# A change to a kernel

A Trainium2 kernel in raw Bass. Each change is traced through the code before it is run; then its result is given, and at the end why.

## The inputs

From the reference program:

~~~python
kernel_name = 'mk_gnn_resnorm_d4_gnn_r32_b39a66'
~~~

The reference program's inputs, by name, type and shape:

~~~text
x: float32 [3125, 256]
src: int32 [53125]
dst: int32 [53125]
edge_attr_8: float32 [53125, 8]
edge_weight: float32 [53125]
L0_gnn_W: float32 [4, 64, 256]
L0_gnn_attn: float32 [4, 128]
L1_gnn_W_in: float32 [256, 256]
L1_gnn_b_in: float32 [256]
L1_gnn_W1: float32 [3, 256, 256]
L1_gnn_b1: float32 [3, 256]
L1_gnn_g1: float32 [3, 256]
L1_gnn_be1: float32 [3, 256]
L1_gnn_W2: float32 [3, 256, 256]
L1_gnn_b2: float32 [3, 256]
L1_gnn_g_out: float32 [3, 256]
L1_gnn_b_out: float32 [3, 256]
L2_gnn_W: float32 [256, 256]
L2_gnn_b: float32 [256]
L3_gnn_W: float32 [256, 256]
L3_gnn_b: float32 [256]
~~~

## The kernel

This version passes the check below. Parts that the changes do not touch are left out, as marked.

~~~python
import concourse.bass as bass
from concourse import mybir
from contextlib import ExitStack, contextmanager
F32 = mybir.dt.float32
I32 = mybir.dt.int32
U32 = mybir.dt.uint32
ALU = mybir.AluOpType
ACT = mybir.ActivationFunctionType
AX = mybir.AxisListType
P = 128
N = 3125
E = 53125
D = 256
H, OUT = 4, 64
# ... lines 15 to 17 left out
NPAD = NT * P
LAST = N - (NT - 1) * P
EC = -(-E // P)
EFULL = E // EC
ETAIL = E - EFULL * EC
# ... lines 23 to 32 stand in the diff
REC = 4
HW = OUT + 1
ZW = H * HW
ZR = ZW + H
AW = ZW + 1
NEG = -1.0e30
SLOPE = 0.01
# ... lines 40 to 42 left out
DEN_EPS = 1e-9
NCOL = 512
CHUNKS = [(c, min(NCOL, NPAD - c)) for c in range(0, NPAD, NCOL)]
# ... lines 46 to 51 stand in the diff
        self.engine, self.sem, self.n = engine, sem, 0
    def __call__(self, instruction):
        instruction.then_inc(self.sem, 1)
        self.n += 1
    def wait(self):
        self.engine.wait_ge(self.sem, self.n)
    def step(self, instruction):
        self(instruction)
        self.wait()
def build(nc, A):
    stages = []
    @contextmanager
    def stage(*names):
        stages.append(names)
        sems = [nc.alloc_semaphore(f"{n}_{len(stages)}") for n in names]
        with nc.Block() as block:
            yield sems, block
        nc.clear_and_free_semaphores(sems)
# ... lines 70 to 77 stand in the diff
        def rows(t):
            return t.rearrange("(t p) f -> p t f", p=P)
        ident = sb("ident", [P, P])
        iota = sb("iota", [P, P])
        x = sb("x", [P, NT, D])
        acc = sb("acc", [P, NT + 1, AW])
        list_dst = sb("edges_by_dst", [P, BLOCKS, REC])
        list_src = sb("edges_by_src", [P, BLOCKS, REC])
        tile_dst = sb("tile_of_group_dst", [P, GROUPS], I32)
        tile_src = sb("tile_of_group_src", [P, GROUPS], I32)
        dst_score = sb("dst_score", [P, NT + 1, H])
        dinv = sb("dinv", [P, NT])
        stats = sb("node_stats", [P, NT, 6])
        meanvar = sb("node_meanvar", [P, NT, 2])
        rstd = sb("node_rstd", [P, NT])
# ... lines 93 to 98 stand in the diff
            weight = sb("weight", [P, EC], F32, pre)
            tile_f = sb("tile_f", [P, EC], F32, pre)
            part = sb("part", [P, EC], I32, pre)
# ... lines 102 to 107 left out
            groups_f = sb("groups_f", [P, NT], F32, pre)
            group_end = sb("group_end", [P, NT], F32, pre)
            offset = sb("offset", [P, NT + 1], F32, pre)
# ... lines 111 to 119 stand in the diff
            pos_stage = sb("pos_stage", [P, 2, SU], U32, pre)
            attr = sb("attr", [125, EA], F32, pre)
            attr_sum = sb("attr_sum", [P, 1], F32, pre)
# ... lines 123 to 125 left out
            ) as ((s_cleared, s_edges, s_const, s_pool, s_chain, s_counted, s_summed, s_read,
                   s_filled, s_x, s_attr, s_attr_sum, s_attr_all), block):
                sums = [ps.enter_context(nc.psum_tensor(f"sums{i}", [P, 2, 32], F32)) for i in range(2)]
                attr_all = ps.enter_context(nc.psum_tensor("attr_all", [P, 1], F32))
                @block.sync
                def _(sp):
                    sp.wait_ge(s_cleared, 1)
                    for name, to in (("dst", key_dst), ("src", key_src), ("edge_weight", weight)):
                        sp.dma_start(to[0:EFULL, :], A[name][0:EFULL * EC].rearrange("(p c) -> p c", c=EC)).then_inc(s_edges, 16)
# ... lines 135 to 159 left out
                def _(dve):
# ... lines 161 to 180 left out
                    def place(n, key, other, rec, pos, tile_of_group):
# ... lines 182 to 195 left out
                        ahead, total = sums[n][:, 0, 0:NT + 1], sums[n][:, 1, 0:NT]
# ... lines 197 to 208 left out
                        for t in range(NT + 1):
# ... lines 210 to 213 left out
                            if t < NT:
                                last(nc.vector.scalar_tensor_tensor(tile_g[:, :], group_id[:, :], group_end[:, t:t + 1],
                                                                    tile_g[:, :], ALU.is_ge, ALU.add))
# ... lines 217 to 223 stand in the diff
                    dve.wait_ge(s_attr_all, 1)
                    last.step(nc.vector.tensor_scalar(zero_mean[:, :], attr_all[:, :], 1.0 / (8 * E), 0.0, ALU.mult, ALU.mult))
                @block.tensor
                def _(pe):
                    pe.wait_ge(s_const, 2)
                    for n in range(2):
                        pe.wait_ge(s_counted, n + 1)
                        nc.tensor.matmul(sums[n][:, 0, 0:NT + 1], before[:, :], count[:, :], start=True, stop=True)
                        nc.tensor.matmul(sums[n][:, 1, 0:NT + 1], every[:, :], count[:, :],
# ... lines 233 to 239 stand in the diff
                    def _(dve):
                        def copy(col, h):
                            nc.vector.tensor_scalar(rec_stage[:, h, :, :], rec[:, bass.ds(col, SU), :], 1.0, None, ALU.mult).then_inc(s_staged, 1)
                            nc.vector.tensor_scalar(pos_stage[:, h, :], pos[:, bass.ds(col, SU)], 1.0, None, ALU.mult).then_inc(s_staged, 1)
                        for h in range(2):
                            copy(h * SU, h)
                        with dve.Fori(1, SITER) as it:
                            for h in range(2):
                                dve.wait_ge(s_scat[h], it * (16 * SU))
                                copy(it * (2 * SU) + h * SU, h)
                    @block.gpsimd
                    def _(pool):
                        with pool.Fori(0, SITER) as it:
                            for h in range(2):
                                pool.wait_ge(s_staged, it * 4 + 2 * h + 2)
                                pool.sem_inc(s_seen, 1)
                                for j in range(SU):
                                    pool.indirect_dma_start(to, bass.IndirectOffsetOnAxis(ap=pos_stage[:, h, j:j + 1], axis=0),
                                                            rec_stage[:, h, j, :], None).then_inc(s_scat[h], 16)
                        for h in range(2):
                            pool.wait_ge(s_scat[h], SITER * 16 * SU)
# ... lines 261 to 269 stand in the diff
        def layer_norm(dve, last, act_sem, sqrt_sem):
            for t in range(NT):
                last(nc.vector.bn_stats(stats[:, t, :], x[:, t, :]))
            last.wait()
            for t in range(NT):
                last(nc.vector.bn_aggr(meanvar[:, t, :], stats[:, t, :]))
            last.wait()
            dve.sem_inc(act_sem, 1)
# ... lines 278 to 282 left out
            last.wait()
# ... lines 284 to 297 left out
                def _(act):
                    for n, (k, t0, nt) in enumerate(units):
                        act.wait_ge(s_turned, n + 1)
                        nc.scalar.activation(xT[:, k, t0 * P:(t0 + nt) * P], turned[n % 4][:, 0:nt * P],
                                             ACT.Copy).then_inc(s_copied, 1)
        def project(tag, loads, width, finish, table, table_width):
            with ExitStack() as ps, stage("s_w", "s_prod", "s_fin", "s_stored") as ((s_w, s_prod, s_fin, s_stored), block):
# ... lines 305 to 326 left out
                def _(dve):
                    if loads:
                        dve.wait_ge(s_w, 16 * len(loads))
                    for t in range(NT):
# ... lines 331 to 396 stand in the diff
        def h0_rows(t, prod):
            if t is None:
# ... lines 399 to 423 left out
        with stage("s_out") as ((s_out,), block):
            @block.sync
            def _(sp):
# ... lines 427 to 439 stand in the diff
        def _(dve):
            nc.vector.memset(acc[:, :, :], 0.0).then_inc(s_clear, 1)
            dve.wait_ge(s_clear, 1)
def residual_norm(nc, stage, v, tag, acc, how):
    x, brow, dinv, rstd, meanvar, eps, big = (v[n] for n in ("x", "brow", "dinv", "rstd", "meanvar", "eps", "big"))
    A = v["A"]
    with stage("s_chain", "s_bias", "s_var", "s_std", "s_pre", "s_tanh") as ((s_chain, s_bias, s_var, s_std, s_pre, s_tanh), block):
        bias = {"unit": "L2_gnn_b", "tanh": "L3_gnn_b", None: None}[how]
        @block.sync
        def _(sp):
            if bias:
                sp.dma_start(brow[:, :], A[bias].rearrange("(a n) -> a n", a=1).broadcast_to([P, D])).then_inc(s_bias, 16)
                sp.wait_ge(s_bias, 16)
# ... lines 453 to 502 left out
def layer_mlp(nc, A, stage, v):
    l, xT, hT, acc, column, ident, sb, rows, node_d = (
# ... lines 505 to 519 left out
                def _(sp):
                    for k in range(KC):
                        sp.dma_start(w[m][:, k, 0:D], weights[m][l, k * P:(k + 1) * P, :]).then_inc(s_w, 16)
                    for i in range(3):
                        for k in range(KC):
                            sp.dma_start(column[:, 3 * m + i, k:k + 1],
                                         A[vectors[3 * m + i]][l, k * P:(k + 1) * P].rearrange("(p a) -> p a", a=1)).then_inc(s_vec, 16)
# ... lines 527 to 581 left out
            def _(act):
                for n, (t0, nt) in enumerate(units):
                    act.wait_ge(s_turned, n + 1)
                    nc.scalar.activation(acc[:, t0:t0 + nt, 0:D], turned[n % 4][:, 0:nt, :], ACT.Copy).then_inc(s_copied, 1)
            @block.sync
            def _(sp):
                if l < LAYERS - 1:
                    for t0 in range(0, NT, 5):
                        sp.wait_ge(s_copied, (t0 + 5 + 1) // 2)
                        sp.dma_start(rows(node_d)[:, t0:t0 + 5, :], acc[:, t0:t0 + 5, 0:D]).then_inc(s_stored, 16)
                    sp.wait_ge(s_stored, 16 * (NT // 5))
def attention(nc, A, stage, v):
    sb, rows, z_d, x, xT, big, acc, ident, iota, w_sb, w2_sb, gathered, select, slot_node, dst_score = (
        v[n] for n in ("sb", "rows", "z_d", "x", "xT", "big", "acc", "ident", "iota", "w_sb", "w2_sb", "gathered",
                       "select", "slot_node", "dst_score"))
    edges, tile_of_group, dinv = v["list_dst"], v["tile_dst"], v["dinv"]
    with ExitStack() as own:
        a_diag = sb("a_diag", [P, KC, 2 * H], F32, own)
        with ExitStack() as ps, stage("s_zero", "s_load", "s_prod", "s_x") as ((s_zero, s_load, s_prod, s_x), block):
# ... lines 601 to 603 left out
            def _(sp):
# ... lines 605 to 610 left out
                for h in range(H):
                    at = (h * OUT) % P
# ... lines 613 to 618 left out
            def _(dve):
                nc.vector.memset(a_diag[:, :, :], 0.0).then_inc(s_zero, 1)
                nc.vector.memset(xT[:, :, N:NPAD], 0.0).then_inc(s_zero, 1)
                nc.vector.memset(acc[:, :, :], 0.0)
                dve.wait_ge(s_prod, 1)
                nc.vector.tensor_copy(heads[:, :, :, OUT], score_w[:, :, 0:H])
                nc.vector.tensor_copy(w_sb[:, :, ZW:ZR], score_w[:, :, H:2 * H]).then_inc(s_x, 1)
                dve.wait_ge(s_x, 1)
            @block.tensor
            def _(pe):
                pe.wait_ge(s_load, 16 * (3 * KC + 2 * H))
                for m in range(KC):
                    for k in range(KC):
                        last = nc.tensor.matmul(score_w[:, m, :], w2_sb[:, k, m * P:(m + 1) * P], a_diag[:, k, :],
                                                start=k == 0, stop=k == KC - 1)
                last.then_inc(s_prod, 1)
# ... lines 635 to 637 left out
            return nc.vector.tensor_copy(big[:, t, 0:ZR], prod[:, 0:ZR])
        v["project"]("z", [], ZR, z_rows, z_d, ZW)
# ... lines 640 to 794 stand in the diff
            def _(act):
                act.wait_ge(s_deg, 1)
                nc.scalar.activation(dinv[:, :], dinv[:, :], ACT.Sqrt).then_inc(s_root, 1)
                act.wait_ge(s_var, 1)
                nc.scalar.activation(v["rstd"][:, :], v["meanvar"][:, :, 1], ACT.Sqrt, bias=v["eps"][:, 0:1]).then_inc(s_std, 1)
            @block.vector
            def _(dve):
                last = Chain(dve, s_chain)
                last.step(nc.vector.tensor_scalar(dinv[:, :], acc[:, 0:NT, ZW], 1.0, None, ALU.add))
                dve.sem_inc(s_deg, 1)
                sums = acc[:, 0:NT, 0:ZW].rearrange("p t (q o) -> p t q o", q=H)
# ... lines 806 to 838 left out
~~~

## The check

Each version is built for the chip and then run in the instruction-level simulator with its race detector on. The run must end, and the outputs must be finite and agree with the reference within bounds. A version can fail by a data race, a semaphore race, a deadlock, NaN or inf, wrong values, a read of memory that it has not written, or a refusal by the build. The simulator fills memory that was never written with NaN and refuses most reads of bytes that still belong to an earlier tile.

## Change 1, to the kernel above

~~~diff
--- before.py
+++ after.py
@@ -23,10 +23,13 @@
 GROUP = 256
 BPG = GROUP // P
 GROUPS = (E + NT * (GROUP - 1)) // GROUP
-GPC = 4
+GPC = 2
 BPC = GPC * BPG
-ITER = GROUPS // (2 * GPC)
-assert GROUPS == ITER * 2 * GPC
+RING = 4
+GPI = RING * GPC
+BPI = GPI * BPG
+ITER = GROUPS // GPI
+assert GROUPS == ITER * GPI
 BLOCKS = GROUPS * BPG
 SLOTS = GROUPS * GROUP
 TRASH = NT
@@ -46,6 +49,10 @@
 SU = 8
 SITER = EC // (2 * SU)
 assert SITER * 2 * SU == EC
+SG = 4
+SB = SG * RING
+SPAIRS = EC // (2 * SB)
+assert SPAIRS * 2 * SB == EC and 2 * SPAIRS < ITER
 EA = E * 8 // 125
 class Chain:
     def __init__(self, engine, sem):
@@ -70,8 +77,9 @@
         nc.all_engine_barrier()
     dram = {n: nc.dram_tensor(n, s, F32).ap() for n, s in (
         ("list_by_dst", [SLOTS + EC, REC]), ("list_by_src", [SLOTS + EC, REC]),
-        ("z_table", [NPAD, ZW]), ("node_table", [NPAD, D]))}
-    list_dst_d, list_src_d, z_d, node_d = (dram[n] for n in ("list_by_dst", "list_by_src", "z_table", "node_table"))
+        ("z_table", [NPAD, ZW]), ("node_table", [NPAD, D]), ("spare", [P, REC]))}
+    list_dst_d, list_src_d, z_d, node_d, spare_d = (
+        dram[n] for n in ("list_by_dst", "list_by_src", "z_table", "node_table", "spare"))
     with ExitStack() as outer:
         def sb(name, shape, dt=F32, where=outer):
             return where.enter_context(nc.sbuf_tensor(name, shape, dt))
@@ -93,6 +101,8 @@
         zero_mean = sb("zero_times_mean", [P, 1])
         eps = sb("eps", [P, 1])
         brow = sb("bias_row", [P, D])
+        rec_src = sb("rec_src", [P, EC, REC])
+        pos_src = sb("pos_src", [P, EC], U32)
         with ExitStack() as pre:
             key_dst = sb("key_dst", [P, EC], I32, pre)
             key_src = sb("key_src", [P, EC], I32, pre)
@@ -111,9 +121,8 @@
             group_id = sb("group_id", [P, GROUPS], F32, pre)
             tile_g = sb("tile_g", [P, GROUPS], F32, pre)
             rec_dst = sb("rec_dst", [P, EC, REC], F32, pre)
-            rec_src = sb("rec_src", [P, EC, REC], F32, pre)
             pos_dst = sb("pos_dst", [P, EC], F32, pre)
-            pos_src = sb("pos_src", [P, EC], F32, pre)
+            pos_src_f = sb("pos_src_f", [P, EC], F32, pre)
             before = sb("before", [P, P], F32, pre)
             every = sb("every", [P, P], F32, pre)
             rec_stage = sb("rec_stage", [P, 2, SU, REC], F32, pre)
@@ -217,7 +226,8 @@
                         last.wait()
                         last(nc.vector.tensor_copy(tile_of_group[:, :], tile_g[:, :]))
                     place(0, key_dst, key_src, rec_dst, pos_dst, tile_dst)
-                    place(1, key_src, key_dst, rec_src, pos_src, tile_src)
+                    place(1, key_src, key_dst, rec_src, pos_src_f, tile_src)
+                    last.step(nc.vector.tensor_copy(pos_src[:, :], pos_src_f[:, :]))
                     dve.wait_ge(s_attr, 16)
                     last.step(nc.vector.reduce_sum(attr_sum[0:125, :], attr[:, :], AX.X))
                     dve.sem_inc(s_attr_sum, 1)
@@ -233,7 +243,7 @@
                                          start=True, stop=True).then_inc(s_summed, 1)
                     pe.wait_ge(s_attr_sum, 1)
                     nc.tensor.matmul(attr_all[:, :], every[:, :], attr_sum[:, :], start=True, stop=True).then_inc(s_attr_all, 1)
-            for rec, pos, to in ((rec_dst, pos_dst, list_dst_d), (rec_src, pos_src, list_src_d)):
+            for rec, pos, to in ((rec_dst, pos_dst, list_dst_d),):
                 with stage("s_staged", "s_scat0", "s_scat1", "s_seen") as ((s_staged, s_scat0, s_scat1, s_seen), block):
                     s_scat = (s_scat0, s_scat1)
                     @block.vector
@@ -261,9 +271,9 @@
         big = sb("big", [P, NT + 1, ZR])
         xT = sb("xT", [P, KC, NPAD])
         hT = big[:, :, :].rearrange("p t f -> p (t f)")[:, 0:KC * NPAD].rearrange("p (k n) -> p k n", k=KC)
-        gathered = sb("gathered", [P, 2, BPC, AW])
-        select = sb("select", [P, 2, BPC, P])
-        slot_node = sb("slot_node", [P, 2, BPC], U32)
+        gathered = sb("gathered", [P, RING, BPC, AW])
+        select = sb("select", [P, RING, BPC, P])
+        slot_node = sb("slot_node", [P, RING, BPC], U32)
         w_sb = sb("w_sb", [P, KC, ZR])
         w2_sb = sb("w2_sb", [P, KC, D])
         column = sb("column", [P, 8, KC])
@@ -331,66 +341,71 @@
                         dve.wait_ge(s_prod, t + 1)
                         finish(t, prod[t % 4]).then_inc(s_fin, 1)
         def aggregate(tag, edges, tile_of_group, weighted):
-            with ExitStack() as ps, stage("s_index", "s_seen", "s_gath0", "s_gath1", "s_select", "s_sum", "s_added") as (
-                    (s_index, s_seen, s_gath0, s_gath1, s_select, s_sum, s_added), block):
-                s_gath = (s_gath0, s_gath1)
-                total = [ps.enter_context(nc.psum_tensor(f"total{i}_{tag}", [P, 512], F32)) for i in range(GPC)]
+            with ExitStack() as ps, stage("s_index", "s_seen", "s_gath0", "s_gath1", "s_gath2", "s_gath3", "s_select",
+                                          "s_sum", "s_added") as (
+                    (s_index, s_seen, *s_gath, s_select, s_sum, s_added), block):
+                total = [ps.enter_context(nc.psum_tensor(f"total{i}_{tag}", [P, 512], F32)) for i in range(GPI)]
                 @block.scalar
                 def _(act):
                     with act.Fori(0, ITER) as it:
-                        for h in range(2):
-                            act.wait_ge(s_sum, it * (2 * GPC) + (h + 1) * GPC)
-                            nc.scalar.activation(slot_node[:, h, :], edges[:, bass.ds(it * (2 * BPC) + h * BPC, BPC), 0],
+                        for r in range(RING):
+                            act.wait_ge(s_sum, it * GPI + (r + 1) * GPC)
+                            nc.scalar.activation(slot_node[:, r, :], edges[:, bass.ds(it * BPI + r * BPC, BPC), 0],
                                                  ACT.Copy).then_inc(s_index, 1)
                 @block.gpsimd
                 def _(pool):
                     with pool.Fori(0, ITER) as it:
-                        for h in range(2):
-                            pool.wait_ge(s_index, it * 2 + h + 1)
+                        for r in range(RING):
+                            pool.wait_ge(s_index, it * RING + (r + 1))
                             pool.sem_inc(s_seen, 1)
                             for j in range(BPC):
-                                pool.indirect_dma_start(gathered[:, h, j, 0:D], None, node_d,
-                                                        bass.IndirectOffsetOnAxis(ap=slot_node[:, h, j:j + 1], axis=0)
-                                                        ).then_inc(s_gath[h], 16)
+                                pool.indirect_dma_start(gathered[:, r, j, 0:D], None, node_d,
+                                                        bass.IndirectOffsetOnAxis(ap=slot_node[:, r, j:j + 1], axis=0)
+                                                        ).then_inc(s_gath[r], 16)
                 @block.tensor
                 def _(pe):
-                    pe.sem_inc(s_sum, 2 * GPC)
+                    pe.sem_inc(s_sum, GPI)
                     with pe.Fori(0, ITER) as it:
-                        for h in range(2):
-                            pe.wait_ge(s_gath[h], it * (16 * BPC) + 16 * BPC)
-                            pe.wait_ge(s_select, it * (2 * BPC) + (h + 1) * BPC)
-                            for g in range(GPC):
-                                pe.wait_ge(s_added, it * (2 * GPC) + h * GPC + g + 1)
+                        for r in range(RING):
+                            pe.wait_ge(s_gath[r], it * (16 * BPC) + 16 * BPC)
+                            pe.wait_ge(s_select, it * BPI + (r + 1) * BPC)
+                            for g in range(r * GPC, (r + 1) * GPC):
+                                pe.wait_ge(s_added, it * GPI + (g + 1))
                                 for b in range(BPG):
-                                    j = g * BPG + b
-                                    last = nc.tensor.matmul(total[g][:, 0:D], select[:, h, j, :], gathered[:, h, j, 0:D],
+                                    j = (g - r * GPC) * BPG + b
+                                    last = nc.tensor.matmul(total[g][:, 0:D], select[:, r, j, :], gathered[:, r, j, 0:D],
                                                             start=b == 0, stop=b == BPG - 1)
                                 last.then_inc(s_sum, 1)
                 @block.vector
                 def _(dve):
-                    dve.sem_inc(s_added, GPC)
+                    def one_hots(it, r):
+                        dve.wait_ge(s_sum, it * GPI + (r + 1) * GPC)
+                        for j in range(BPC):
+                            at = edges[:, bass.ds(it * BPI + (r * BPC + j), 1), :]
+                            if weighted:
+                                one = nc.vector.tensor_scalar(select[:, r, j, :], iota[:, :], at[:, 0, 1:2], at[:, 0, 2:3],
+                                                              ALU.is_equal, ALU.mult)
+                            else:
+                                one = nc.vector.tensor_scalar(select[:, r, j, :], iota[:, :], at[:, 0, 1:2], None, ALU.is_equal)
+                            one.then_inc(s_select, 1)
+                    def add(it, r):
+                        for g in range(r * GPC, (r + 1) * GPC):
+                            group = it * GPI + g
+                            t = dve.value_load(tile_of_group[0:1, bass.ds(group, 1)], min_val=0, max_val=TRASH)
+                            dve.wait_ge(s_sum, group + (GPI + 1))
+                            dve.wait_ge(s_added, group + GPI)
+                            nc.vector.tensor_tensor(acc[:, bass.ds(t, 1), 0:D], total[g][:, 0:D],
+                                                    acc[:, bass.ds(t, 1), 0:D], ALU.add).then_inc(s_added, 1)
+                    dve.sem_inc(s_added, GPI)
                     with dve.Fori(0, ITER) as it:
-                        for h in range(2):
-                            dve.wait_ge(s_sum, it * (2 * GPC) + (h + 1) * GPC)
-                            for j in range(BPC):
-                                block_ = it * (2 * BPC) + (h * BPC + j)
-                                if weighted:
-                                    one = nc.vector.tensor_scalar(select[:, h, j, :], iota[:, :],
-                                                                  edges[:, bass.ds(block_, 1), 1],
-                                                                  edges[:, bass.ds(block_, 1), 2], ALU.is_equal, ALU.mult)
-                                else:
-                                    one = nc.vector.tensor_scalar(select[:, h, j, :], iota[:, :],
-                                                                  edges[:, bass.ds(block_, 1), 1], None, ALU.is_equal)
-                                one.then_inc(s_select, 1)
-                            for g in range(GPC):
-                                group = it * (2 * GPC) + (h * GPC + g)
-                                t = dve.value_load(tile_of_group[0:1, bass.ds(group, 1)], min_val=0, max_val=TRASH)
-                                dve.wait_ge(s_sum, group + (2 * GPC + 1))
-                                dve.wait_ge(s_added, group + GPC)
-                                nc.vector.tensor_tensor(acc[:, bass.ds(t, 1), 0:D], total[g][:, 0:D],
-                                                        acc[:, bass.ds(t, 1), 0:D], ALU.add).then_inc(s_added, 1)
-        reload_lists(nc, stage, list_dst, list_src, list_dst_d, list_src_d)
+                        for r in range(RING):
+                            one_hots(it, r)
+                            if r:
+                                add(it, r - 1)
+                        add(it, RING - 1)
+        reload_list(nc, stage, list_dst, list_dst_d)
         attention(nc, A, stage, locals())
+        reload_list(nc, stage, list_src, list_src_d)
         to_feature_major(x, "h0")
         bias_load = lambda name: (brow[:, :], A[name].rearrange("(a n) -> a n", a=1).broadcast_to([P, D]))
         load_w = lambda to, w: [(to[:, k, 0:D], w[k * P:(k + 1) * P, :]) for k in range(KC)]
@@ -427,13 +442,12 @@
                 sp.dma_start(A["out"][0:(NT - 1) * P, :].rearrange("(t p) f -> p t f", p=P), x[:, 0:NT - 1, :]).then_inc(s_out, 16)
                 sp.dma_start(A["out"][(NT - 1) * P:N, :], x[0:LAST, NT - 1, :]).then_inc(s_out, 16)
                 sp.wait_ge(s_out, 32)
-def reload_lists(nc, stage, list_dst, list_src, list_dst_d, list_src_d):
-    with stage("s_lists") as ((s_lists,), block):
+def reload_list(nc, stage, to, of):
+    with stage("s_list") as ((s_list,), block):
         @block.sync
         def _(sp):
-            for to, of in ((list_dst, list_dst_d), (list_src, list_src_d)):
-                sp.dma_start(to[:, :, :], of[0:SLOTS, :].rearrange("(b p) w -> p b w", p=P)).then_inc(s_lists, 16)
-            sp.wait_ge(s_lists, 32)
+            sp.dma_start(to[:, :, :], of[0:SLOTS, :].rearrange("(b p) w -> p b w", p=P)).then_inc(s_list, 16)
+            sp.wait_ge(s_list, 16)
 def clear(nc, stage, acc):
     with stage("s_clear") as ((s_clear,), block):
         @block.vector
@@ -640,155 +654,260 @@
         top = sb("top", [P, NT + 1, H], F32, own)
         peak = sb("peak", [P, NT + 1, H], F32, own)
         masked = sb("masked", [P, H, GROUP], F32, own)
-        miss = sb("miss", [P, GROUP], F32, own)
+        miss = sb("miss", [P, 2, GROUP], F32, own)
+        rec_stage = sb("rec_stage_src", [P, 2, SB, REC], F32, own)
+        pos_stage = sb("pos_stage_src", [P, 2, SB], U32, own)
+        zero_rec = sb("zero_rec", [P, REC], F32, own)
+        slot_number = sb("slot_number", [P, 1], U32, own)
+        rec_src, pos_src, spare_d = v["rec_src"], v["pos_src"], v["spare_d"]
         select_t = sb("select_t", [P, GROUP], F32, own)
         block_top = sb("block_top", [P, H], F32, own)
         node_side = sb("node_side", [P, 2 * H], F32, own)
         raised = sb("raised", [P, H], F32, own)
-        keep = sb("keep", [P, H], F32, own)
+        keep = sb("keep", [P, 2, H], F32, own)
         logit = sb("logit", [P, BPG, H], F32, own)
         logit2 = sb("logit2", [P, BPG, H], F32, own)
         with stage("s_init") as ((s_init,), block):
+            @block.gpsimd
+            def _(pool):
+                nc.gpsimd.iota(slot_number[:, :], [[1, 1]], 0, channel_multiplier=1)
             @block.vector
             def _(dve):
                 nc.vector.memset(top[:, :, :], NEG)
+                nc.vector.memset(zero_rec[:, :], 0.0)
                 nc.vector.memset(peak[:, :, :], NEG * SLOPE)
                 nc.vector.memset(gathered[:, :, :, ZW:AW], 1.0)
                 nc.vector.tensor_copy(dst_score[:, 0:NT, :], big[:, 0:NT, ZW:ZR]).then_inc(s_init, 1)
                 dve.wait_ge(s_init, 1)
-        names = ("s_index", "s_seen", "s_gath0", "s_gath1", "s_hot", "s_miss", "s_masked", "s_turned", "s_top", "s_chain",
-                 "s_nodes", "s_keep", "s_seln", "s_side", "s_logit", "s_exp", "s_row", "s_sum", "s_added")
+        names = ("s_index", "s_seen", "s_gath0", "s_gath1", "s_gath2", "s_gath3", "s_hot", "s_miss", "s_masked", "s_hot_t",
+                 "s_masked_t", "s_chain", "s_nodes", "s_keep", "s_select_t", "s_side", "s_logit", "s_exp", "s_row",
+                 "s_sum", "s_scaled", "s_added", "s_stage0", "s_stage1", "s_scat0", "s_scat1")
         with ExitStack() as ps, stage(*names) as (
-                (s_index, s_seen, s_gath0, s_gath1, s_hot, s_miss, s_masked, s_turned, s_top, s_chain,
-                 s_nodes, s_keep, s_seln, s_side, s_logit, s_exp, s_row, s_sum, s_added), block):
-            s_gath = (s_gath0, s_gath1)
+                (s_index, s_seen, s_gath0, s_gath1, s_gath2, s_gath3, s_hot, s_miss, s_masked, s_hot_t,
+                 s_masked_t, s_chain, s_nodes, s_keep, s_select_t, s_side, s_logit, s_exp, s_row,
+                 s_sum, s_scaled, s_added, s_stage0, s_stage1, s_scat0, s_scat1), block):
+            s_gath, s_stage, s_scat = (s_gath0, s_gath1, s_gath2, s_gath3), (s_stage0, s_stage1), (s_scat0, s_scat1)
             masked_t = ps.enter_context(nc.psum_tensor("masked_t", [P, H, GROUP], F32))
-            hot_t = ps.enter_context(nc.psum_tensor("hot_t", [P, GROUP], F32))
+            hot_t = ps.enter_context(nc.psum_tensor("hot_t", [P, 512], F32))
             side = ps.enter_context(nc.psum_tensor("side", [P, BPG, 2 * H], F32))
-            total = ps.enter_context(nc.psum_tensor("total", [P, 512], F32))
+            total = [ps.enter_context(nc.psum_tensor(f"total{i}", [P, 512], F32)) for i in range(2)]
+            def wait(engine, sem, value):
+                if not isinstance(value, int) or value > 0:
+                    engine.wait_ge(sem, value)
+            def place_of(g):
+                g = g % GPI
+                return g // GPC, (g % GPC) * BPG
+            def turns(engine, body):
+                body(0, first=True, last=False)
+                with engine.Fori(1, ITER - 1) as it:
+                    body(it, first=False, last=False)
+                body(ITER - 1, first=False, last=True)
+            @block.sync
+            def _(sp):
+                with sp.Fori(0, SPAIRS) as i:
+                    for h in range(2):
+                        sp.wait_ge(s_scat[h], i * (16 * SB) + 16)
+                        col = i * (2 * SB) + h * SB
+                        sp.dma_start(rec_stage[:, h, :, :], rec_src[:, bass.ds(col, SB), :]).then_inc(s_stage[h], 16)
+                        sp.dma_start(pos_stage[:, h, :], pos_src[:, bass.ds(col, SB)]).then_inc(s_stage[h], 16)
             @block.gpsimd
             def _(pool):
-                with pool.Fori(0, ITER) as it:
-                    for h in range(2):
-                        pool.wait_ge(s_index, it * 2 + h + 1)
+                def turn(it, h, pair):
+                    for r in range(RING):
+                        pool.wait_ge(s_index, it * RING + (r + 1))
                         pool.sem_inc(s_seen, 1)
                         for j in range(BPC):
-                            pool.indirect_dma_start(gathered[:, h, j, 0:ZW], None, z_d,
-                                                    bass.IndirectOffsetOnAxis(ap=slot_node[:, h, j:j + 1], axis=0)
-                                                    ).then_inc(s_gath[h], 16)
+                            pool.indirect_dma_start(gathered[:, r, j, 0:ZW], None, z_d,
+                                                    bass.IndirectOffsetOnAxis(ap=slot_node[:, r, j:j + 1], axis=0)
+                                                    ).then_inc(s_gath[r], 16)
+                        if pair is not None:
+                            if r == 0:
+                                pool.wait_ge(s_stage[h], pair * 32 + 32)
+                                pool.sem_inc(s_seen, 1)
+                            for j in range(r * SG, (r + 1) * SG):
+                                pool.indirect_dma_start(
+                                    v["list_src_d"], bass.IndirectOffsetOnAxis(ap=pos_stage[:, h, j:j + 1], axis=0),
+                                    rec_stage[:, h, j, :], None).then_inc(s_scat[h], 16)
+                for h in range(2):
+                    pool.indirect_dma_start(
+                        spare_d, bass.IndirectOffsetOnAxis(ap=slot_number[:, 0:1], axis=0),
+                        zero_rec[:, :], None).then_inc(s_scat[h], 16)
+                turn(0, 0, None)
+                with pool.Fori(0, SPAIRS) as pair:
+                    for h in range(2):
+                        turn(pair * 2 + (h + 1), h, pair)
+                for it in range(2 * SPAIRS + 1, ITER):
+                    turn(it, 0, None)
+                for h in range(2):
+                    pool.wait_ge(s_scat[h], 16 * SB * SPAIRS + 16)
             @block.scalar
             def _(act):
-                with act.Fori(0, ITER) as it:
-                    for h in range(2):
-                        act.wait_ge(s_sum, it * (2 * GPC) + (h + 1) * GPC)
-                        nc.scalar.activation(slot_node[:, h, :], edges[:, bass.ds(it * (2 * BPC) + h * BPC, BPC), 0],
-                                             ACT.Copy).then_inc(s_index, 1)
-                        act.wait_ge(s_gath[h], it * (16 * BPC) + 16 * BPC)
-                        for g in range(GPC):
-                            n = it * (2 * GPC) + (h * GPC + g)
-                            act.wait_ge(s_miss, n + 1)
-                            act.wait_ge(s_sum, n + 2 * GPC)
-                            for b in range(BPG):
-                                for q in range(H):
-                                    ins = nc.scalar.activation(
-                                        masked[:, q, b * P:(b + 1) * P], miss[:, b * P:(b + 1) * P], ACT.Identity,
-                                        bias=gathered[:, h, g * BPG + b, q * HW + OUT:q * HW + HW])
-                            ins.then_inc(s_masked, 1)
-                            act.wait_ge(s_turned, n * 2 + 1)
-                            nc.scalar.activation(select_t[:, :], hot_t[:, :], ACT.Copy).then_inc(s_seln, 1)
-                            act.wait_ge(s_nodes, n + 1)
-                            nc.scalar.activation(keep[:, :], raised[:, :], ACT.Exp).then_inc(s_keep, 1)
-                            act.wait_ge(s_logit, n + 1)
-                            nc.scalar.activation(
-                                gathered[:, h, g * BPG:(g + 1) * BPG, 0:ZW].rearrange("p b (q o) -> p b q o", q=H)[:, :, :, OUT],
-                                logit[:, :, :], ACT.Exp).then_inc(s_exp, 1)
+                def index(it, r):
+                    nc.scalar.activation(slot_node[:, r, :], edges[:, bass.ds(it * BPI + r * BPC, BPC), 0],
+                                         ACT.Copy).then_inc(s_index, 1)
+                def mask_scores(it, g):
+                    n = it * GPI + g
+                    r, b0 = place_of(g)
+                    act.wait_ge(s_gath[r], (it + g // GPI) * (16 * BPC) + 16 * BPC)
+                    act.wait_ge(s_miss, n + 1)
+                    wait(act, s_masked_t, n)
+                    for b in range(BPG):
+                        for q in range(H):
+                            ins = nc.scalar.activation(masked[:, q, b * P:(b + 1) * P], miss[:, g % 2, b * P:(b + 1) * P],
+                                                       ACT.Identity, bias=gathered[:, r, b0 + b, q * HW + OUT:q * HW + HW])
+                    ins.then_inc(s_masked, 1)
+                def copy_hot(it, g):
+                    n = it * GPI + g
+                    act.wait_ge(s_hot_t, n + 1)
+                    wait(act, s_side, n)
+                    nc.scalar.activation(select_t[:, :], hot_t[:, 0:GROUP], ACT.Copy).then_inc(s_select_t, 1)
+                def body(it, first, last):
+                    for g in range(GPI):
+                        n = it * GPI + g
+                        r, b0 = place_of(g)
+                        if not (last and g == GPI - 1):
+                            mask_scores(it, g + 1)
+                        act.wait_ge(s_nodes, n + 1)
+                        wait(act, s_added, n - 1)
+                        nc.scalar.activation(keep[:, g % 2, :], raised[:, :], ACT.Exp).then_inc(s_keep, 1)
+                        if not (last and g == GPI - 1):
+                            copy_hot(it, g + 1)
+                        act.wait_ge(s_logit, n + 1)
+                        nc.scalar.activation(
+                            gathered[:, r, b0:b0 + BPG, 0:ZW].rearrange("p b (q o) -> p b q o", q=H)[:, :, :, OUT],
+                            logit[:, :, :], ACT.Exp).then_inc(s_exp, 1)
+                        if g % GPC == 0:
+                            c = (g // GPC - 1) % RING
+                            ahead = 1 if g else 0
+                            if not (last and ahead):
+                                wait(act, s_sum, n)
+                                index(it + ahead, c)
+                for r in range(RING - 1):
+                    index(0, r)
+                mask_scores(0, 0)
+                copy_hot(0, 0)
+                turns(act, body)
             @block.tensor
             def _(pe):
-                pe.sem_inc(s_sum, 2 * GPC)
-                with pe.Fori(0, ITER) as it:
-                    for h in range(2):
-                        for g in range(GPC):
-                            n = it * (2 * GPC) + (h * GPC + g)
-                            pe.wait_ge(s_hot, n + 1)
-                            for b in range(BPG):
-                                ins = nc.tensor.transpose(hot_t[:, b * P:(b + 1) * P], select[:, h, g * BPG + b, :], ident[:, :])
-                            ins.then_inc(s_turned, 1)
-                            pe.wait_ge(s_masked, n + 1)
-                            for q in range(H):
-                                for b in range(BPG):
-                                    ins = nc.tensor.transpose(masked_t[:, q, b * P:(b + 1) * P],
-                                                              masked[:, q, b * P:(b + 1) * P], ident[:, :])
-                            ins.then_inc(s_turned, 1)
-                            pe.wait_ge(s_seln, n + 1)
-                            pe.wait_ge(s_nodes, n + 1)
-                            for b in range(BPG):
-                                ins = nc.tensor.matmul(side[:, b, :], select_t[:, b * P:(b + 1) * P], node_side[:, :],
-                                                       start=True, stop=True)
-                            ins.then_inc(s_side, 1)
-                            pe.wait_ge(s_row, n + 1)
-                            pe.wait_ge(s_added, n + 1)
-                            for b in range(BPG):
-                                ins = nc.tensor.matmul(total[:, 0:AW], select[:, h, g * BPG + b, :],
-                                                       gathered[:, h, g * BPG + b, :], start=b == 0, stop=b == BPG - 1)
-                            ins.then_inc(s_sum, 1)
+                def turn_hot(it, g):
+                    n = it * GPI + g
+                    r, b0 = place_of(g)
+                    pe.wait_ge(s_hot, n + 1)
+                    wait(pe, s_select_t, n)
+                    for b in range(BPG):
+                        ins = nc.tensor.transpose(hot_t[:, b * P:(b + 1) * P], select[:, r, b0 + b, :], ident[:, :])
+                    ins.then_inc(s_hot_t, 1)
+                def turn_masked(it, g):
+                    n = it * GPI + g
+                    pe.wait_ge(s_masked, n + 1)
+                    wait(pe, s_nodes, n)
+                    for q in range(H):
+                        for b in range(BPG):
+                            ins = nc.tensor.transpose(masked_t[:, q, b * P:(b + 1) * P],
+                                                      masked[:, q, b * P:(b + 1) * P], ident[:, :])
+                    ins.then_inc(s_masked_t, 1)
+                def body(it, first, last):
+                    for g in range(GPI):
+                        n = it * GPI + g
+                        r, b0 = place_of(g)
+                        end = last and g == GPI - 1
+                        if not end:
+                            turn_hot(it, g + 1)
+                        pe.wait_ge(s_select_t, n + 1)
+                        pe.wait_ge(s_nodes, n + 1)
+                        wait(pe, s_logit, n)
+                        for b in range(BPG):
+                            ins = nc.tensor.matmul(side[:, b, :], select_t[:, b * P:(b + 1) * P], node_side[:, :],
+                                                   start=True, stop=True)
+                        ins.then_inc(s_side, 1)
+                        if not end:
+                            turn_masked(it, g + 1)
+                        pe.wait_ge(s_row, n + 1)
+                        wait(pe, s_added, n - 1)
+                        for b in range(BPG):
+                            ins = nc.tensor.matmul(total[g % 2][:, 0:AW], select[:, r, b0 + b, :],
+                                                   gathered[:, r, b0 + b, :], start=b == 0, stop=b == BPG - 1)
+                        ins.then_inc(s_sum, 1)
+                turn_hot(0, 0)
+                turn_masked(0, 0)
+                turns(pe, body)
             @block.vector
             def _(dve):
-                dve.sem_inc(s_added, 1)
-                dve.sem_inc(s_chain, 1)
-                STEPS = 8
-                with dve.Fori(0, ITER) as it:
-                    for h in range(2):
-                        for g in range(GPC):
-                            n = it * (2 * GPC) + (h * GPC + g)
-                            c = [n * STEPS + 1]
-                            def link(ins):
-                                ins.then_inc(s_chain, 1)
-                                c[0] = c[0] + 1
-                                dve.wait_ge(s_chain, c[0])
-                            t = dve.value_load(tile_of_group[0:1, bass.ds(n, 1)], min_val=0, max_val=TRASH)
-                            dve.wait_ge(s_sum, n + 2 * GPC)
-                            for b in range(BPG):
-                                at = edges[:, bass.ds(n * BPG + b, 1), 1]
-                                ins = nc.vector.tensor_scalar(select[:, h, g * BPG + b, :], iota[:, :], at, None, ALU.is_equal)
-                            ins.then_inc(s_hot, 1)
-                            for b in range(BPG):
-                                at = edges[:, bass.ds(n * BPG + b, 1), 1]
-                                ins = nc.vector.tensor_scalar(miss[:, b * P:(b + 1) * P], iota[:, :], at, NEG,
-                                                              ALU.not_equal, ALU.mult)
-                            ins.then_inc(s_miss, 1)
-                            dve.wait_ge(s_turned, n * 2 + 2)
-                            link(nc.vector.tensor_reduce(block_top[:, :], masked_t[:, :, :], AX.X, ALU.max))
-                            link(nc.vector.tensor_tensor(top[:, bass.ds(t, 1), :], top[:, bass.ds(t, 1), :], block_top[:, :], ALU.max))
-                            link(nc.vector.tensor_tensor(block_top[:, :], top[:, bass.ds(t, 1), :],
-                                                         dst_score[:, bass.ds(t, 1), :], ALU.add))
-                            link(nc.vector.scalar_tensor_tensor(node_side[:, H:2 * H], block_top[:, :], SLOPE, block_top[:, :],
-                                                                ALU.mult, ALU.max))
-                            nc.vector.tensor_scalar(node_side[:, 0:H], dst_score[:, bass.ds(t, 1), :], 1.0, None, ALU.mult)
-                            link(nc.vector.tensor_tensor(raised[:, :], peak[:, bass.ds(t, 1), :], node_side[:, H:2 * H],
-                                                         ALU.subtract))
-                            nc.vector.tensor_scalar(peak[:, bass.ds(t, 1), :], node_side[:, H:2 * H], 1.0, None, ALU.mult).then_inc(s_nodes, 1)
-                            dve.wait_ge(s_side, n + 1)
-                            scores = gathered[:, h, g * BPG:(g + 1) * BPG, 0:ZW].rearrange("p b (q o) -> p b q o", q=H)
-                            link(nc.vector.tensor_tensor(logit[:, :, :], scores[:, :, :, OUT], side[:, :, 0:H], ALU.add))
-                            link(nc.vector.scalar_tensor_tensor(logit2[:, :, :], logit[:, :, :], SLOPE, logit[:, :, :],
-                                                                ALU.mult, ALU.max))
-                            link(nc.vector.tensor_tensor(logit2[:, :, :], logit2[:, :, :], side[:, :, H:2 * H], ALU.subtract))
-                            nc.vector.tensor_scalar(logit[:, :, :], logit2[:, :, :], 0.0, None, ALU.min).then_inc(s_logit, 1)
-                            dve.wait_ge(s_exp, n + 1)
-                            for b in range(BPG):
-                                row = scores[:, b, :, :]
-                                ins = nc.vector.tensor_tensor(row[:, :, 0:OUT], row[:, :, 0:OUT],
-                                                              row[:, :, OUT:HW].broadcast_to([P, H, OUT]), ALU.mult)
-                            ins.then_inc(s_row, 1)
-                            dve.wait_ge(s_keep, n + 1)
-                            sums = acc[:, bass.ds(t, 1), 0:ZW].rearrange("p a (q o) -> p (a q) o", q=H)
-                            dve.wait_ge(s_added, n + 1)
-                            nc.vector.tensor_tensor(sums, sums, keep[:, :].rearrange("p (q a) -> p q a", a=1).broadcast_to([P, H, HW]),
-                                                    ALU.mult).then_inc(s_top, 1)
-                            dve.wait_ge(s_top, n + 1)
-                            dve.wait_ge(s_sum, n + (2 * GPC + 1))
-                            nc.vector.tensor_tensor(acc[:, bass.ds(t, 1), :], total[:, 0:AW], acc[:, bass.ds(t, 1), :],
-                                                    ALU.add).then_inc(s_added, 1)
+                LINKS = 8
+                def one_hots(it, g):
+                    n = it * GPI + g
+                    r, b0 = place_of(g)
+                    wait(dve, s_sum, n - (GPI - 1))
+                    wait(dve, s_masked, n - 1)
+                    for b in range(BPG):
+                        at = edges[:, bass.ds(n * BPG + b, 1), 1]
+                        ins = nc.vector.tensor_scalar(select[:, r, b0 + b, :], iota[:, :], at, None, ALU.is_equal)
+                    ins.then_inc(s_hot, 1)
+                    for b in range(BPG):
+                        at = edges[:, bass.ds(n * BPG + b, 1), 1]
+                        ins = nc.vector.tensor_scalar(miss[:, g % 2, b * P:(b + 1) * P], iota[:, :], at, NEG,
+                                                      ALU.not_equal, ALU.mult)
+                    ins.then_inc(s_miss, 1)
+                def add(n, g, t):
+                    dve.wait_ge(s_keep, n + 1)
+                    wait(dve, s_added, n)
+                    sums = acc[:, bass.ds(t, 1), 0:ZW].rearrange("p a (q o) -> p (a q) o", q=H)
+                    nc.vector.tensor_tensor(sums, sums,
+                                            keep[:, g % 2, :].rearrange("p (q a) -> p q a", a=1).broadcast_to([P, H, HW]),
+                                            ALU.mult).then_inc(s_scaled, 1)
+                    dve.wait_ge(s_scaled, n + 1)
+                    dve.wait_ge(s_sum, n + 1)
+                    nc.vector.tensor_tensor(acc[:, bass.ds(t, 1), :], total[g % 2][:, 0:AW], acc[:, bass.ds(t, 1), :],
+                                            ALU.add).then_inc(s_added, 1)
+                def tile_of(n):
+                    return dve.value_load(tile_of_group[0:1, bass.ds(n, 1)], min_val=0, max_val=TRASH)
+                def body(it, first, last):
+                    before = None if first else tile_of(it * GPI - 1)
+                    for g in range(GPI):
+                        n = it * GPI + g
+                        r, b0 = place_of(g)
+                        c = [n * LINKS]
+                        def link(ins):
+                            ins.then_inc(s_chain, 1)
+                            c[0] = c[0] + 1
+                            dve.wait_ge(s_chain, c[0])
+                        t = tile_of(n)
+                        dve.wait_ge(s_masked_t, n + 1)
+                        link(nc.vector.tensor_reduce(block_top[:, :], masked_t[:, :, :], AX.X, ALU.max))
+                        link(nc.vector.tensor_tensor(top[:, bass.ds(t, 1), :], top[:, bass.ds(t, 1), :], block_top[:, :], ALU.max))
+                        link(nc.vector.tensor_tensor(block_top[:, :], top[:, bass.ds(t, 1), :],
+                                                     dst_score[:, bass.ds(t, 1), :], ALU.add))
+                        nc.vector.tensor_scalar(node_side[:, 0:H], dst_score[:, bass.ds(t, 1), :], 1.0, None, ALU.mult)
+                        link(nc.vector.scalar_tensor_tensor(node_side[:, H:2 * H], block_top[:, :], SLOPE, block_top[:, :],
+                                                            ALU.mult, ALU.max))
+                        wait(dve, s_keep, n)
+                        link(nc.vector.tensor_tensor(raised[:, :], peak[:, bass.ds(t, 1), :], node_side[:, H:2 * H],
+                                                     ALU.subtract))
+                        nc.vector.tensor_scalar(peak[:, bass.ds(t, 1), :], node_side[:, H:2 * H], 1.0, None,
+                                                ALU.mult).then_inc(s_nodes, 1)
+                        if not (first and g == 0):
+                            add(n - 1, (g - 1) % GPI, before)
+                        before = t
+                        if not (last and g >= GPI - 2):
+                            one_hots(it, g + 2)
+                        dve.wait_ge(s_side, n + 1)
+                        scores = gathered[:, r, b0:b0 + BPG, 0:ZW].rearrange("p b (q o) -> p b q o", q=H)
+                        link(nc.vector.tensor_tensor(logit2[:, :, :], scores[:, :, :, OUT], side[:, :, 0:H], ALU.add))
+                        link(nc.vector.scalar_tensor_tensor(logit2[:, :, :], logit2[:, :, :], SLOPE, logit2[:, :, :],
+                                                            ALU.mult, ALU.max))
+                        link(nc.vector.tensor_tensor(logit2[:, :, :], logit2[:, :, :], side[:, :, H:2 * H], ALU.subtract))
+                        nc.vector.tensor_scalar(logit[:, :, :], logit2[:, :, :], 0.0, None, ALU.min).then_inc(s_logit, 1)
+                        dve.wait_ge(s_exp, n + 1)
+                        for b in range(BPG):
+                            row = scores[:, b, :, :]
+                            ins = nc.vector.tensor_tensor(row[:, :, 0:OUT], row[:, :, 0:OUT],
+                                                          row[:, :, OUT:HW].broadcast_to([P, H, OUT]), ALU.mult)
+                        ins.then_inc(s_row, 1)
+                    if last:
+                        add(n, GPI - 1, before)
+                one_hots(0, 0)
+                one_hots(0, 1)
+                turns(dve, body)
         rden = sb("rden", [P, NT, H], F32, own)
         with stage("s_chain", "s_deg", "s_root", "s_var", "s_std") as ((s_chain, s_deg, s_root, s_var, s_std), block):
             @block.scalar
~~~

### Trace

1. Hunks in order.
- Constants: GPC 4 to 2; RING=4, GPI=8, BPI=16, BPC=4; SG=4, SB=16, SPAIRS.
- DRAM: new `spare` [P, REC].
- SBUF: `rec_src`, `pos_src` (now U32) move to the outer stack; `pos_src_f` is new in `pre`.
- The scatter stage covers only the dst list.
- `gathered`, `select`, `slot_node` become four slots deep.
- `aggregate`: eight PSUM totals, four gather semaphores, adds one slot late.
- `reload_list` is split; the src list is loaded after attention.
- Attention: software pipeline on all engines, src scatters on Pool, staging on sync, two totals, doubled `miss` and `keep`, new `zero_rec` and `slot_number`.

2. Constants. EC=416, NT=25, GROUPS=59500//256=232. ITER=232/8=29, so the assert holds. SPAIRS=416/32=13; 13*32=416 and 26<29 hold. Old and new ring depth in blocks is 16 both ways, so the three ring buffers keep their size.

3. Space. Outer growth is 416*16+416*4=8320 bytes per partition; attention adds about 2 KiB. The printed outer buffers sum to roughly 164 KB and attention's own to about 10 KB, below 208 KiB. PSUM: `aggregate` has 8 totals of 2 KiB, exactly 8 banks. Attention has masked_t 2, hot_t 1, side 1, totals 2, at most 6 banks when each is bank-aligned.

4. `pos_src`. `place(1, ..., pos_src_f, ...)` writes the float form as before. Inside it `last.wait()` precedes the last copy, and `last.step(nc.vector.tensor_copy(pos_src...))` waits for its own end. Sync reads it in a later stage. `rec_src` keeps its name and writer. Ordered.

5. `aggregate`, semaphores. PE adds 8 to `s_sum`. ACT at it, r waits `it * GPI + (r + 1) * GPC`: trip 0, r=0 needs 2, met by the initial 8; trip 1, r=0 needs 10, meaning groups 0 and 1 are done. The last, 28*8+8=232, needs groups through 223. PE waits `s_added >= it*8+g+1`: trip 1, g=0 needs 9, so the add of group 0 is done before bank 0 is rewritten. DVE adds wait `s_sum >= group+9`, the group itself. DVE makes slot r, then adds slot r-1; PE needs only slots already made. No cycle. Bank g is touched by PE and DVE alternately.

6. Attention, does the pipeline have a cycle? For group g, DVE waits `s_masked_t` g+1. That is PE's `turn_masked(g)`, placed in body g-1 after side g-1, and needs ACT's `mask_scores(g)` at the start of its body g-1. That needs `s_miss` g+1 from `one_hots(g)`, issued in DVE body g-2 or the prologue. `add(g-1)` needs `s_sum` g: PE's total g-1, needing `s_row` g from the end of DVE body g-1. `s_side` g+1 needs `s_select_t` g+1 (copy_hot(g) in ACT body g-1) and `s_nodes` g+1, already sent. ACT's `copy_hot(g+1)` needs `s_hot_t` g+2 and `s_side` g+1, neither waiting on exp g. `s_exp` g+1 needs `s_logit` g+1. Every wait points backwards; no cycle.

7. Ends. At it=0 non-positive integer waits are skipped. For it=1..27 the smallest expression is `n - 7` in `one_hots(it, 2)`: 10-7=3. At it=28, g=7, `turn_hot`, `mask_scores` and `copy_hot` are guarded; g>=6 skips `one_hots`; `add(n, 7, before)` closes group 231. The index g+1=8 gives r=0 and a gather wait of `(it+1)*64+64`, the next round.

8. Indices. The prologue does slots 0, 1, 2. At g=0, c=3 and ahead=0, waiting `s_sum >= it*8`: the old slot 3 is consumed. At g=2, c=0, ahead=1, waiting it*8+2: groups 0 and 1 are consumed. The order is 0,1,2,3,0..., matching Pool's `it*RING+(r+1)`. The last trip issues only slot 3.

9. Reuse of buffers. `select` slot: `s_sum >= n-7` is the end of group n-8. `miss[g%2]`: `s_masked >= n-1` ends n-2. `masked`: `s_masked_t >= n`. `masked_t`: `s_nodes >= n`, after the reduce's link. `hot_t`: `s_select_t >= n`. `select_t`: `s_side >= n`. `side`: `s_logit >= n`. `raised`: `s_keep >= n`. `keep[g%2]` and `total[g%2]`: `s_added >= n-1`, the add of n-2. `node_side` is rewritten after DVE saw `s_side` of the earlier group. `peak` is read back after `s_side`, which follows `s_nodes`. DVE reads `gathered` behind `s_masked_t`, which follows ACT's `s_gath` wait. All covered, as the Trainium skill requires for a same-engine read after write too.

10. Links. Reduce, max, add, leaky maximum, raised: five; logit2: three. That is LINKS=8, and `c = [n * LINKS]` starts from 0. Consistent; the total is 1856.

11. Scatter staging. Pool primes each `s_scat[h]` with 16. Sync trip 0 waits 16, trip 1 waits 272, trip 12 waits 3088. Each round adds 16*16=256. Pool waits `s_stage[h] >= pair*32+32`, the full count of two copies. The end wait is 256*13+16=3344. Every wait takes the full total of what is in flight, which is what the Trainium skill demands of DMA semaphores. Scatter turns are 1..26, then 27 and 28 without. Columns reach 12*32+16+16=416.

12. Is `slot_number` written before use? The iota carries no increment. The s_init block ends and `nc.all_engine_barrier()` follows. The kernel's old `aggregate` left its final `s_added` increment and write to `acc` unwaited at block end too, so the stage end has to supply that completion. The Trainium skill warns that Pool order alone does not join the Q7 cores, so this rests on the block end.

13. Two priming scatters both write `spare_d` rows 0..127 from `slot_number`, with no wait between. Are they ordered? By the Trainium skill's DMA page two DMAs of one queue are not ordered in their writes, so this is a real write-write overlap on paper. Both carry zeros from `zero_rec` and nothing reads `spare_d`, so values cannot suffer. Whether the detector charges it depends on its handling of indirect destinations on one Pool queue. The former scatters were also unordered on one tensor, but at distinct edge slots, so they do not settle it.

14. The src list. `list_src_d` is filled with scatters inside attention, all awaited by Pool at 3344 before the block ends; `reload_list` for src comes afterwards and before aggregation. The printed attention reads only `list_dst`. Slots that no edge reaches depend on the earlier fill, in lines left out, which the change does not touch.

15. Forecast. Deadlock, slot reuse, banks and counts close. The ranked risks are the duplicated write of `spare` (B), then the iota without an increment. The riskiest compute access, DVE's read of `total[g % 2]` beside PE's next write, is closed by `wait(pe, s_added, n - 1)` and the second bank. A pass is more likely than not, with the spare overlap as the main doubt.

Verdict before the run: it passes the check (chance of passing: 64 in 100).

### Result

The version failed with a data race.

~~~text
RaceCondition: Single-core race (core 0)
WRITE(spare) without proper synchronization with prior op WRITE(spare) that updates s_scat0_7 to 16, but this WRITE only waited on s_scat0_7 >= 0. Both are SDMA packets (numbered per (queue, engine) ring, over the whole run, in the order their producers registered them): prior is packet #416 on SWDGE queue 0 (qPoolDynamic) engine 0; current is packet #417 on SWDGE queue 0 (qPoolDynamic) engine 0: same ring (engine 0), but no packet from #416 up to (not including) #417 carries DMB or WB, and a bit on the later packet itself orders nothing before it. Remedy: DMB or WB on the earlier packet (or o [cut]
Prior Instruction I-1156 :  PL DMACopy out=[dt.float32@spare_set:[[4, 128], [1, 4]]] in=[dt.float32@zero_rec_set:[[4, 128], [1, 4]], dt.uint32@slot_number_set:[[1, 128], [1, 1]], R[Pool_last_index_1154]] queue=qPoolDynamic mode=Copy oob_is_err=True cce_op=AluOpType.bypass single_packet=False ant_dge_precooked=False  update:S[s_scat0_7]+=16
Current Instruction I-1159 :  PL DMACopy out=[dt.float32@spare_set:[[4, 128], [1, 4]]] in=[dt.float32@zero_rec_set:[[4, 128], [1, 4]], dt.uint32@slot_number_set:[[1, 128], [1, 1]], R[Pool_last_index_1157]] queue=qPoolDynamic mode=Copy oob_is_err=True cce_op=AluOpType.bypass single_packet=False ant_dge_precooked=False  update:S[s_scat1_7]+=16
~~~

## Why change 1 failed

Another version passed the same check. Against the failing version:

~~~diff
--- before.py
+++ after.py
@@ -77,9 +77,9 @@
         nc.all_engine_barrier()
     dram = {n: nc.dram_tensor(n, s, F32).ap() for n, s in (
         ("list_by_dst", [SLOTS + EC, REC]), ("list_by_src", [SLOTS + EC, REC]),
-        ("z_table", [NPAD, ZW]), ("node_table", [NPAD, D]), ("spare", [P, REC]))}
-    list_dst_d, list_src_d, z_d, node_d, spare_d = (
-        dram[n] for n in ("list_by_dst", "list_by_src", "z_table", "node_table", "spare"))
+        ("z_table", [NPAD, ZW]), ("node_table", [NPAD, D]))}
+    list_dst_d, list_src_d, z_d, node_d = (
+        dram[n] for n in ("list_by_dst", "list_by_src", "z_table", "node_table"))
     with ExitStack() as outer:
         def sb(name, shape, dt=F32, where=outer):
             return where.enter_context(nc.sbuf_tensor(name, shape, dt))
@@ -657,9 +657,7 @@
         miss = sb("miss", [P, 2, GROUP], F32, own)
         rec_stage = sb("rec_stage_src", [P, 2, SB, REC], F32, own)
         pos_stage = sb("pos_stage_src", [P, 2, SB], U32, own)
-        zero_rec = sb("zero_rec", [P, REC], F32, own)
-        slot_number = sb("slot_number", [P, 1], U32, own)
-        rec_src, pos_src, spare_d = v["rec_src"], v["pos_src"], v["spare_d"]
+        rec_src, pos_src = v["rec_src"], v["pos_src"]
         select_t = sb("select_t", [P, GROUP], F32, own)
         block_top = sb("block_top", [P, H], F32, own)
         node_side = sb("node_side", [P, 2 * H], F32, own)
@@ -668,13 +666,9 @@
         logit = sb("logit", [P, BPG, H], F32, own)
         logit2 = sb("logit2", [P, BPG, H], F32, own)
         with stage("s_init") as ((s_init,), block):
-            @block.gpsimd
-            def _(pool):
-                nc.gpsimd.iota(slot_number[:, :], [[1, 1]], 0, channel_multiplier=1)
             @block.vector
             def _(dve):
                 nc.vector.memset(top[:, :, :], NEG)
-                nc.vector.memset(zero_rec[:, :], 0.0)
                 nc.vector.memset(peak[:, :, :], NEG * SLOPE)
                 nc.vector.memset(gathered[:, :, :, ZW:AW], 1.0)
                 nc.vector.tensor_copy(dst_score[:, 0:NT, :], big[:, 0:NT, ZW:ZR]).then_inc(s_init, 1)
@@ -704,12 +698,16 @@
                 body(ITER - 1, first=False, last=True)
             @block.sync
             def _(sp):
-                with sp.Fori(0, SPAIRS) as i:
+                def load(i, h):
+                    col = i * (2 * SB) + h * SB
+                    sp.dma_start(rec_stage[:, h, :, :], rec_src[:, bass.ds(col, SB), :]).then_inc(s_stage[h], 16)
+                    sp.dma_start(pos_stage[:, h, :], pos_src[:, bass.ds(col, SB)]).then_inc(s_stage[h], 16)
+                for h in range(2):
+                    load(0, h)
+                with sp.Fori(1, SPAIRS) as i:
                     for h in range(2):
-                        sp.wait_ge(s_scat[h], i * (16 * SB) + 16)
-                        col = i * (2 * SB) + h * SB
-                        sp.dma_start(rec_stage[:, h, :, :], rec_src[:, bass.ds(col, SB), :]).then_inc(s_stage[h], 16)
-                        sp.dma_start(pos_stage[:, h, :], pos_src[:, bass.ds(col, SB)]).then_inc(s_stage[h], 16)
+                        sp.wait_ge(s_scat[h], i * (16 * SB))
+                        load(i, h)
             @block.gpsimd
             def _(pool):
                 def turn(it, h, pair):
@@ -728,10 +726,6 @@
                                 pool.indirect_dma_start(
                                     v["list_src_d"], bass.IndirectOffsetOnAxis(ap=pos_stage[:, h, j:j + 1], axis=0),
                                     rec_stage[:, h, j, :], None).then_inc(s_scat[h], 16)
-                for h in range(2):
-                    pool.indirect_dma_start(
-                        spare_d, bass.IndirectOffsetOnAxis(ap=slot_number[:, 0:1], axis=0),
-                        zero_rec[:, :], None).then_inc(s_scat[h], 16)
                 turn(0, 0, None)
                 with pool.Fori(0, SPAIRS) as pair:
                     for h in range(2):
@@ -739,7 +733,7 @@
                 for it in range(2 * SPAIRS + 1, ITER):
                     turn(it, 0, None)
                 for h in range(2):
-                    pool.wait_ge(s_scat[h], 16 * SB * SPAIRS + 16)
+                    pool.wait_ge(s_scat[h], 16 * SB * SPAIRS)
             @block.scalar
             def _(act):
                 def index(it, r):
~~~

The fault is the pair of priming scatters:

`for h in range(2): pool.indirect_dma_start(spare_d, ...slot_number[:, 0:1]..., zero_rec[:, :], None).then_inc(s_scat[h], 16)`

`slot_number` comes from an iota with `channel_multiplier=1`, so both scatters address rows 0 to 127 of `spare`. I-1156 raises `s_scat0_7`. I-1159 raises `s_scat1_7`, and Pool waits on nothing between them. The message reports packets #416 and #417 on one ring with no DMB or WB, and a wait of only `s_scat0_7 >= 0`.

The deciding rule is in the message and in the Trainium skill's DMA page: descriptors on one engine's queue start in order, but a later one may finish its write first. The message names DMB or WB barrier bits on the earlier packet as a remedy, but by that page those bits are set inside the descriptor generators, so the ordering a kernel author has is a wait on the completion semaphore.

The scatters existed only to supply the credit of 16 that sync's trip 0 waited for. The repair deletes `spare`, `zero_rec`, `slot_number` and both scatters. It peels the first load of each half, starts the loop at 1 with `i * (16 * SB)`, and drops the 16 from Pool's last wait, making it 3328. The overlap is gone, so this is a cure.

Only the checker objects: both scatters carry zeros and no printed line reads `spare`, so either landing order leaves the same bytes. Chip behaviour was not run.

The trace in hindsight. Step 13 found the exact pair and called it "a real write-write overlap on paper". It then left the matter open on "its handling of indirect destinations on one Pool queue", and step 15 forecast a pass.

What went wrong was letting harmless values outweigh the rule. The check fails a version by a data race on memory, and equal data is no exemption. The step had already cited the skill page that denies order between writes within a queue, and the printed code shows no `wait_ge` between the two scatters and two different semaphores.

The contrast it drew also pointed to failure. The passing kernel's edge scatters carry no wait between them within a batch of `SU` either, and likely pass because their rows differ, while here `slot_number[:, 0:1]` gives both scatters identical rows.

The counts of steps 5, 7, 10 and 11 hold on recount. The second doubt, the iota without an increment in step 12, is not what the message reports, and the passing version removes it with `slot_number`.

To carry over. When scatters are added only to prime semaphores, check whether two of them name the same destination rows with no completion wait between them. One Pool queue does not order their writes, and identical, unread data does not excuse them from the race detector.
